# A change to a kernel

A Trainium2 kernel in raw Bass. Each change is traced through the code before it is run; then its result is given, and at the end why.

## The inputs

The reference program's inputs, by name, type and shape:

~~~text
L0_attn_x: float32 [2, 512, 256]
L0_attn_in_proj_w: float32 [10272, 256]
L0_attn_conv_w: float32 [6144, 1, 4]
L0_attn_conv_b: float32 [6144]
L0_attn_dt_bias: float32 [32]
L0_attn_A_log: float32 [32]
L0_attn_D: float32 [32]
L0_attn_norm_w: float32 [4096]
L0_attn_out_proj_w: float32 [256, 4096]
L0_ffn_expert_bias: float32 [8]
L0_ffn_gate_w: float32 [8, 256]
L0_ffn_w1: float32 [8, 128, 256]
L0_ffn_w2: float32 [8, 256, 128]
L0_ffn_w3: float32 [8, 128, 256]
L0_ffn_sw1: float32 [128, 256]
L0_ffn_sw2: float32 [256, 128]
L0_ffn_sw3: float32 [128, 256]
L0_c: float32 [2, 256]
L0_wmod: float32 [256, 1536]
L1_attn_Wq: float32 [128, 256]
L1_attn_Wk: float32 [128, 256]
L1_attn_Wv: float32 [256, 256]
L1_attn_Wo: float32 [256, 256]
L1_ffn_w_shared1: float32 [256, 176]
L1_ffn_w_shared2: float32 [176, 256]
L1_ffn_w1: float32 [8, 256, 176]
L1_ffn_w2: float32 [8, 176, 256]
L1_ffn_w_router: float32 [256, 8]
L1_c: float32 [2, 256]
L1_wmod: float32 [256, 1536]
~~~

## The kernel

This version passes the check below. Parts that the changes do not touch are left out, as marked.

~~~python
from contextlib import ExitStack
import concourse.bass as bass
from concourse import mybir
B, S, D = 2, 512, 256
T = B * S
P = 128
KT = D // P
NT = T // P
TB = S // P
H = 32
G = 8
NG = 8
HG = H // NG
LN_EPS = 1e-5
RMS_EPS = 1e-6
# ... lines 16 to 18 left out
FT = (E1, -(-E1 * HID1 // P))
SHARED = (1, 2)
RING = 4
K = 32
QG = 4
NQ = P // QG
OC = QG * 5
QB32 = 32
CQ = ((0, 0), (0, 1), (0, 2), (1, 0), (1, 1), (2, 0))
HS = 2 * QG
NS = P // HS
ROWS = len(CQ) * 2 * HS
# ... lines 31 to 33 left out
NEG = -3.0e38
# ... lines 35 to 37 left out
C_BLOCK = C_LOWER + E * E
C_IOTA = C_BLOCK + QG
CH = 8
PIECES = 3
def build_block(nc, io, stop=None):
# ... lines 43 to 46 left out
    with ctx:
        def sb(name, shape, dt=fp32):
            return ctx.enter_context(nc.sbuf_tensor(name, shape, dt))
        def sem(name):
            return ctx.enter_context(nc.semaphore(name))
        bank = [ctx.enter_context(nc.psum_tensor(f"bank{n}", [P, 512], fp32)) for n in range(8)]
        x_sb = sb("x_sb", [P, NT, D])
        acc = sb("acc", [P, NT, D])
        xT = sb("xT", [P, 4, S])
        hT = xT[:, :, :].rearrange("p (k c) s -> p k (c s)", k=KT)
        hTs = sb("hTs", [P, 2, KT, T], bf16)
        cst = sb("cst", [P, CST])
        ident, tri, ones = cst[:, 0:P], cst[:, P:2 * P], cst[:, 2 * P:3 * P]
        identb = sb("identb", [P, P], bf16)
        minusb = sb("minusb", [P, P], bf16)
# ... lines 62 to 68 left out
        stats = sb("stats", [P, NT, 6])
# ... lines 70 to 76 left out
        def sb(name, shape, dt=fp32):
            return scan.enter_context(nc.sbuf_tensor(name, shape, dt))
# ... lines 79 to 126 left out
        def sb(name, shape, dt=fp32):
            return later.enter_context(nc.sbuf_tensor(name, shape, dt))
# ... lines 129 to 145 left out
        uc = sb("uc", [P, 2, S])
# ... lines 147 to 152 stand in the diff
        wo = sb("wo", [P, KT, D])
        QP = B * PIECES * S
        qpr = sb("qpr", [P, QP + 2 * S])
        qp = qpr[:, 0:QP].bitcast(bf16).rearrange("p (b c s n) -> p b c s n", b=B, c=PIECES, s=2)
        qrest = qpr[:, QP:].rearrange("p (s n) -> p s n", s=2)
        qd = nc.dram_tensor("qd", (B, P, PIECES, 2, S), bf16, kind="Internal").ap()
        ksd = sb("ksd", [P, B + 2, S])
        ks, kd = ksd[:, 0:B], ksd[:, B:]
        wk = acc[:, :, :].rearrange("p t d -> p (t d)").rearrange("p (s n k) -> p s n k", s=2, n=2)
        hit = wk[:, :, 1, :]
        m8 = sb("m8", [P, 2, 2, 8])
        e8 = sb("e8", [P, 2, 8])
        ext = sb("ext", [P, B, 2])
        rk = hTs[:, 0].rearrange("p k t -> p (k t)").bitcast(fp32)[:, 0:2 * S].rearrange("p (a s) -> p a s", a=2)
        codes = sb("codes", [P, 2 * S])
        code = codes[:, 0:3 * S // 2].bitcast(bf16).rearrange("p (s n) -> p s n", s=3)
        cdT = codes[:, 3 * S // 2:].bitcast(bf16).rearrange("p (t h) -> p t h", t=TB)
        words = sb("words", [P, TB * PIECES * 2 * P])
        PV = words[:, :].bitcast(bf16).rearrange("p (t c w h) -> p t c w h", t=TB, c=PIECES, w=4)
# ... lines 172 to 180 stand in the diff
        Ex = sb("Ex", [P, 2, 4, S])
        O5 = sb("O5", [P, TB, P, 5])
        exf = Ex[:, 0].rearrange("p a b -> p (a b)")
        qr = Ex[:, 1].rearrange("p (b c) n -> p b c n", b=B)
# ... lines 185 to 189 left out
        pv1 = OH[:, TB - 1, 1].rearrange("p g h -> p (g h)").bitcast(fp32).rearrange("p (q n) -> p q n", q=4)
        def ends(n, words):
            return OHw[:, n:n + words]
        sums = (O5[:, :, :, :], ends(0, 5 * S).rearrange("p (t h c) -> p t h c", t=TB, c=5))
        v1 = hT[:, :, 0:S]
        qm = [hT[:, b, S:B * S].rearrange("p (t h) -> p t h", t=TB) for b in range(B)]
        nm, rden, att, attT, xo1 = ([], [], [], [], [])
# ... lines 197 to 203 left out
        other = ends(21 * S, S).rearrange("p (t h) -> p t h", t=TB)
# ... lines 205 to 237 left out
        QB, VB = (0, 1, 3, 4), (2, 5)
# ... lines 239 to 248 stand in the diff
        TILES = tuple([(b, pos) for b in range(B) for pos in range(FT[L])] for L in range(2))
        def last_tile(L, b):
            return max(m for m, (b0, _) in enumerate(TILES[L]) if b0 == b)
# ... lines 252 to 270 left out
        NWT = 11
        ROOT = 12
# ... lines 273 to 300 left out
        def _(sp):
# ... lines 302 to 361 left out
            def weight_rows(L, own_b):
                sp.wait_ge(q["cbT_done"], B * L + own_b + 1)
                own = slice(own_b * S, (own_b + 1) * S)
                sp.dma_start(cbd[L][:, own], room[L].cbT[:, own]).then_inc(q["d_cbd"], 16)
                sp.wait_ge(q["d_cbd"], 16 * (B * L + own_b + 1))
                for m in range(B * FT[L]):
                    b, pos, f = tile(L, m)
                    if b == own_b and pos >= SHARED[L]:
                        j = weighted(L, m) - 1
                        if j >= RING:
                            L0, m0 = weighted_tiles[j - RING]
                            if L0:
                                sp.wait_ge(q["fh_done"], hidden_tiles(1, m0))
                            else:
                                sp.wait_ge(q["fa_done"], j - RING + 1)
                        for e, p0, p1 in spans(L, f):
                            sp.dma_start(room[L].sS[p0:p1, j % RING, :], cbd[L, e, b * S:(b + 1) * S].partition_broadcast(p1 - p0))\
                                .then_inc(d_sw[j % RING], 16)
            rows = io["out"].rearrange("(t p) d -> p t d", p=P)
            def store(t0, t1):
                sp.dma_start(rows[:, t0:t1], x_sb[:, t0:t1, :]).then_inc(q["d_out"], 16)
            experts_load(0)
            sp.wait_ge(q["out_done"], TB * (N // HG))
# ... lines 385 to 395 stand in the diff
                    for sign in range(2):
                        row = (2 * m + sign) * HS
                        sp.dma_start(qst[row:row + HS, own, :],
                                     qd[b, :, piece, sign, :].rearrange("(g e) n -> e g n", e=HS)[:, own, :])\
                            .then_inc(d_qst[half], 16)
            for b in range(B):
                sp.wait_ge(q["a_qw"], b + 1)
# ... lines 403 to 409 stand in the diff
            for half in range(2):
                sp.wait_ge(q["a_PV"], NQ // 8 * (half + 1))
                query_rows(1, half)
# ... lines 413 to 415 left out
            sp.wait_ge(q["xf_done"], B + 1)
# ... lines 417 to 422 left out
        def _(pe):
# ... lines 424 to 445 left out
            def turned_rows(n, b, ft, out):
                pe.wait_ge(q["xh_done"], n * B + b + 1)
                for t in range(TB):
                    row = xh1[:, t, :] if n == 2 and b else acc[:, b * TB + t, :]
                    last = nc.tensor.transpose(out[:, t * P:(t + 1) * P], row[:, ft * P:(ft + 1) * P], ident)
                last.then_inc(q["tr_done"], 1)
# ... lines 452 to 692 left out
            def drain():
# ... lines 694 to 702 left out
                out_product(1, k, bank[DRAIN[1]])
# ... lines 704 to 709 stand in the diff
                def products(m):
# ... lines 711 to 717 left out
                    pe.wait_ge(q["fw_done"], (FT[0] if L else 0) + pos + 1)
# ... lines 719 to 733 left out
                def second_batch(m):
                    if m in (3, 4):
                        turned_rows(1, 1, m - 3, bank[1 + m])
                    if m == 5:
                        pe.wait_ge(q["hT_done"], 4 + 2 * KT)
# ... lines 739 to 744 stand in the diff
                        pe.wait_ge(q["a_attd"], 2)
                        for kt in range(KT):
                            turned_heads(1, kt, bank[(1, 3)[kt]]).then_inc(q["a_attT"], 1)
                    if m == 3:
                        for half in range(2):
                            pe.wait_ge(q["a_attc"], KT)
                            heads_out(1, half, bank[(1, 3)[half]]).then_inc(q["a_out"], 1)
# ... lines 752 to 778 left out
                for m in range(B * nf):
# ... lines 780 to 794 left out
# ... lines 795 to 848 stand in the diff
                    elif n < 2:
                        pe.wait_ge(q["a_b7c"], n) if n else pe.wait_ge(q["a_kt"], 8)
                        pe.wait_ge(q["a_att"], 1)
# ... lines 852 to 856 left out
                    elif n < 6:
                        pe.wait_ge(q["a_b7c"], 4) if n == 4 else pe.wait_ge(q["hT_done"], 13)
# ... lines 859 to 864 left out
# ... lines 865 to 902 stand in the diff
                    def spread(i, n):
                        j = 4 * n + i
                        c = NQ * b + j
# ... lines 906 to 958 left out
                    def turned_weights_of_keys(x):
# ... lines 960 to 962 left out
                        for e in range(NQ // 4):
                            own = KW[:, NQ // 4 * (x % 2) + e, :, :, :].rearrange("p m s h -> p (m s h)")
                            last = nc.tensor.transpose(cT_[0:ROWS, e * P:(e + 1) * P], own, identb[:])
                        last.then_inc(q["a_kwt"], 1)
# ... lines 967 to 973 stand in the diff
                    for side in range(2):
# ... lines 975 to 981 stand in the diff
# ... lines 982 to 1004 left out
        def _(act):
            act.wait_ge(q["d_c"], 16)
            nc.scalar.activation(sc[:], cT[:], ACT.Tanh, scale=0.5).then_inc(q["thc_done"], 1)
            def modulated(n, L, b, ft, rows):
                act.wait_ge(q["tr_done"], 4 * n + b * KT + ft + 1)
                nc.scalar.activation(hT[:, ft, b * S:(b + 1) * S], rows[:, :], ACT.Identity,
                                     bias=mods[:, L, 2 * (n % 2), ft, b:b + 1],
                                     scale=mods[:, L, 2 * (n % 2) + 1, ft, b:b + 1]).then_inc(q["hT_done"], 1)
# ... lines 1013 to 1192 left out
            for s in range(1, N + 2):
                scan_slot(s)
                if s == GATES[0] - 1:
                    act.wait_ge(q["c_bc"], 2 * B * G)
                    nc.scalar.activation(scb, sc[:, 0:KT * B].unsqueeze(2).to_broadcast([P, KT * B, P]), ACT.Copy)\
# ... lines 1198 to 1203 stand in the diff
                    act.wait_ge(q["rt_p"], b + 1)
                    nc.scalar.activation(room[L].pr[:, b * TB:(b + 1) * TB, :].rearrange("p t e -> p (t e)"), logits, ACT.Tanh,
                                         scale=0.5).then_inc(q["rt_act"], 1)
# ... lines 1207 to 1229 left out
                    act.wait_ge(q["fu"], tiles(L, m))
# ... lines 1231 to 1238 left out
                for m in range(B * nf):
                    hidden(m)
                    if L == 0 and m in (3, 4):
                        modulated(1, 0, 1, m - 3, bank[1 + m])
                    if L == 0 and m == 5:
# ... lines 1244 to 1249 stand in the diff
                        for kt in range(KT):
                            act.wait_ge(q["a_attT"], kt + 1)
                            nc.scalar.activation(attT[1][:, kt, :], bank[(1, 3)[kt]][:, :], ACT.Copy)\
# ... lines 1253 to 1260 left out
                    if L == 0 and m == 9:
                        act.wait_ge(q["out_done"], TB * (N // HG))
                        nc.scalar.activation(scb1, sc[:, KT * B:].unsqueeze(2).to_broadcast([P, KT * B, P]), ACT.Copy)\
# ... lines 1264 to 1335 stand in the diff
                        act.wait_ge(q["a_kwt"], 4 * b + x + 1)
                        nc.scalar.activation(KT_[:, NU * x:NU * (x + 1), :].rearrange("p e h -> p (e h)"),
                                             bank[TURNS[x]][:, :].bitcast(bf16)[0:ROWS, :], ACT.Copy)\
# ... lines 1339 to 1371 left out
        def _(dve):
            count = [0]
            def link(ins):
                count[0] += 1
                ins.then_inc(q["dve_seq"], 1)
                dve.wait_ge(q["dve_seq"], count[0])
# ... lines 1378 to 1381 left out
            def row_stats(b0, b1):
                for t in range(b0 * TB, b1 * TB):
                    last = nc.vector.bn_stats(stats[:, t, :], x_sb[:, t, :])
                link(last)
                row_spread(b0, b1)
            def row_spread(b0, b1):
                for t in range(b0 * TB, b1 * TB):
                    last = nc.vector.bn_aggr(mv[:, t, :], stats[:, t, :])
                link(last)
                part = slice(b0 * TB, b1 * TB)
                link(nc.vector.tensor_scalar(nwt[:, 2, part], mv[:, part, 1], LN_EPS, None, ALU.add))
# ... lines 1393 to 1410 left out
            def normal_rows(b0, b1, aside=None):
                for b in range(b0, b1):
                    for t in range(b * TB, (b + 1) * TB):
                        row = acc[:, t, :] if aside is None else aside[:, t - b0 * TB, :]
                        last = nc.vector.tensor_scalar(row, x_sb[:, t, :], mv[:, t, 0:1], rstd[:, t:t + 1],
                                                       ALU.subtract, ALU.mult)
                    last.then_inc(q["xh_done"], 1)
# ... lines 1418 to 1692 left out
            def joined_heads(b):
                hs = slice(P // 2, P)
                inverse(b, hs)
                for j in range(2):
                    last = nc.vector.copy_predicated(sums[b][:, :, hs, 2 + j],
                                                     qm[b][:, :, hs].bitcast(mybir.dt.uint32), sums[b][:, :, hs, j])
                link(last)
                for j in range(2):
# ... lines 1701 to 1706 stand in the diff
                    part = slice(b * TB, (b + 1) * TB)
# ... lines 1708 to 1769 left out
                def heads_ended(m):
# ... lines 1771 to 1787 left out
                        shares(1)
# ... lines 1789 to 1810 stand in the diff
                        dve.wait_ge(q["fh_done"], m - 1)
                    dve.wait_ge(q["fu"], tiles(0, m))
# ... lines 1813 to 1824 left out
                        dve.wait_ge(q["fu"], tiles(0, m))
# ... lines 1826 to 1833 left out
                def add_experts(b):
# ... lines 1835 to 1851 left out
                    dve.wait_ge(q["xf_done"], L * B + b + 1)
                for m in range(B * nf):
                    ahead = L == 0 and m + 1 < B * nf and tile(0, m + 1)[1] >= SHARED[0]
# ... lines 1855 to 1920 stand in the diff
                    if n < 2:
                        last = nc.vector.tensor_copy(attT[0][:, n, :], seventh)
# ... lines 1923 to 1935 stand in the diff
                    dve.wait_ge(q["a_cT"], b + 1)
                    nc.vector.tensor_copy(cdT.rearrange("p t h -> p (t h)"),
                                          bank[CB_[b]][:, :].bitcast(bf16)[:, 0:TB * P]).then_inc(q["a_cTc"], 1)
                    dve.wait_ge(q["a_cTc"], b + 1)
                def one_hots(b, side, k0, k1):
                    if b and side:
                        dve.wait_ge(q["a_pv"], 4 * (b + 1))
# ... lines 1943 to 2043 left out
        def _(pool):
# ... lines 2045 to 2113 left out
            for s in range(1, N + 2):
                scan_slot(s)
                if s == 1:
# ... lines 2117 to 2122 stand in the diff
                    f = (own + pos) % nf
# ... lines 2124 to 2148 left out
                for m in range(B * nf):
                    b, pos, _ = tile(L, m)
# ... lines 2151 to 2198 stand in the diff
            heads()
            low_halves(1, lambda: joined_heads(1))
def kernel(**inputs):
# ... lines 2202 to 2207 left out
    I, GN = H * P, G * P
# ... lines 2209 to 2247 left out
    wqk = np.stack([a("L1_attn_Wq").T, a("L1_attn_Wk").T]).reshape(2, KT, P, P).transpose(2, 0, 1, 3)
    wv = a("L1_attn_Wv").reshape(P, 2, D).transpose(2, 1, 0).reshape(KT, P, D).transpose(1, 0, 2)
# ... lines 2250 to 2262 left out
    io = {n: nc.dram_tensor(f"in_{n}", v.shape, mybir.dt.from_np(v.dtype), kind="ExternalInput").ap()
          for n, v in feeds.items()}
    io["out"] = nc.dram_tensor("out", (T, D), mybir.dt.float32, kind="ExternalOutput").ap()
# ... lines 2266 to 2268 left out
~~~

## The check

Each version is built for the chip and then run in the instruction-level simulator with its race detector on. The run must end, and the outputs must be finite and agree with the reference within bounds. A version can fail by a data race, a semaphore race, a deadlock, NaN or inf, wrong values, a read of memory that it has not written, or a refusal by the build. The simulator fills memory that was never written with NaN and refuses most reads of bytes that still belong to an earlier tile.

## Change 1, to the kernel above

~~~diff
--- before.py
+++ after.py
@@ -147,6 +147,7 @@
         later.close()
         def sb(name, shape, dt=fp32):
             return ctx.enter_context(nc.sbuf_tensor(name, shape, dt))
+        OH = sb("OH", [P, TB, 2, NQ, P], bf16)
         wqkv = sb("wqkv", [P, 2 * KT * P + KT * D])
         wqk = wqkv[:, 0:2 * KT * P].rearrange("p (m k n) -> p m k n", m=2, k=KT)
         wv = wqkv[:, 2 * KT * P:].rearrange("p (k n) -> p k n", k=KT)
@@ -172,9 +173,9 @@
         gat = sb("gat", [P, 2 * NQ, 2, QG])
         oc = sb("oc", [P, 2, S])
         qst = sb("qst", [ROWS, NS, S], bf16)
-        KT_ = sb("KT_", [ROWS, NQ, P], bf16)
+        ktv = sb("ktv", [P, 4 * S])
+        KT_ = ktv[0:ROWS, :].bitcast(bf16).rearrange("p (g n) -> p g n", n=P)
         sgn = sb("sgn", [P, S])
-        OH = sb("OH", [P, TB, 2, NQ, P], bf16)
         minus4 = sb("minus4", [P, QG])
         KW = sb("KW", [P, NQ // 2, len(CQ), 2, HS], bf16)
         VW = sb("VW", [P, NQ, QG, 5])
@@ -239,10 +240,11 @@
         DRAIN = (6, 7, 5, 4)
         OUT = ((6, 7), (4, 5))
         GB = (0, 4)
-        QA = (0, 7)
+        QA = (7, 7)
+        KA = (6, 1)
         TAKEN = (0, 3, 4, 1, 6, 7) + VB
         TURNS = (0, 3, 6, 7)
-        CB_ = (2, 7)
+        CB_ = (0, 7)
         GATES = (49, 51, 53)
         NU = NQ // 4
         ASIDE = ((4, 5), (2, 2.5, 3, 3.5, 6, 6.5, 8))
@@ -385,11 +387,10 @@
             weight_rows(0, 0)
             for kt in range(KT):
                 sp.dma_start(wm1[kt], io["wmod"][1, :, kt, :]).then_inc(q["d_wm"], 16)
-            weight_rows(0, 1)
-            sp.wait_ge(q["fu"], B * FT[0])
             sp.dma_start(wqk[:], io["wqk"]).then_inc(q["d_attn"], 16)
             sp.dma_start(wv[:], io["wv"]).then_inc(q["d_attn"], 16)
             sp.dma_start(wo[:], io["wo"]).then_inc(q["d_attn"], 16)
+            weight_rows(0, 1)
             def query_rows(b, half):
                 own = slice(NS // 2 * half, NS // 2 * (half + 1))
                 for m, (piece, _) in enumerate(CQ):
@@ -403,7 +404,6 @@
                 sp.dma_start(qd[b], qp[:, b]).then_inc(q["d_qd"], 16)
                 if b == 0:
                     sp.wait_ge(q["d_qd"], 16)
-                    sp.wait_ge(q["xf_done"], B)
                     for half in range(2):
                         query_rows(0, half)
             sp.wait_ge(q["d_qd"], 16 * B)
@@ -704,6 +704,28 @@
                 pe.wait_ge(q["yc_done"], N)
                 out_product(2, k, bank[DRAIN[2]])
             drain()
+            def keys_queries(b):
+                pe.wait_ge(q["hT_done"], 8 + KT * (b + 1))
+                hb = slice(b * S, (b + 1) * S)
+                for m in (1, 0):
+                    for kt in range(KT):
+                        last = nc.tensor.matmul(bank[(QA, KA)[m][b]][:, :], wqk[:, m, kt, :], hT[:, kt, hb],
+                                                start=kt == 0, stop=kt == KT - 1)
+                    last.then_inc(q["a_qk"], 1)
+            def values(b, half, out):
+                for t in range(2):
+                    tok = (b * TB + 2 * half + t) * P
+                    for kt in range(KT):
+                        last = nc.tensor.matmul(out[:, t * D:(t + 1) * D], hT[:, kt, tok:tok + P], wv[:, kt, :],
+                                                start=kt == 0 and t == 0, stop=kt == KT - 1,
+                                                skip_group_check=True)
+                return last
+            def turned_keys(b, m, out):
+                pe.wait_ge(q["a_kd"], 2 * b + m + 1)
+                for t in range(TB):
+                    last = nc.tensor.matmul(out[:, t * P:(t + 1) * P], kd[:, m, t * P:(t + 1) * P], ident,
+                                            is_transpose=True, start=t == 0, stop=True, skip_group_check=True)
+                return last
             def experts(L):
                 n0, nf = 2 * L + 1, FT[L]
                 w13n = 2 if L == 0 else 1
@@ -739,6 +761,23 @@
                         routes(0, 1, bank[4])
                     if m == 7:
                         turned_weights(0, 1, bank[5])
+                    if m == 12:
+                        for ft in range(KT):
+                            turned_rows(2, 0, ft, bank[6 + ft])
+                def heads_begun(m):
+                    if m == 12:
+                        pe.wait_ge(q["d_attn"], 48)
+                        keys_queries(0)
+                    if m == 13:
+                        pe.wait_ge(q["a_qkc"], 1)
+                        pe.wait_ge(q["a_qr"], 1)
+                        for half in range(2):
+                            last = values(0, half, bank[6 + half])
+                        last.then_inc(q["a_v"], 1)
+                    if m == 15:
+                        pe.wait_ge(q["a_pvs"], 2)
+                        for n in range(2):
+                            turned_keys(0, n, bank[6 + n]).then_inc(q["a_kT"], 1)
                 def heads_ended(m):
                     if m == 2:
                         pe.wait_ge(q["a_att"], 2)
@@ -795,54 +834,20 @@
                     if L and m == 0:
                         turned_weights(1, 0, bank[5])
                     rows_out(m)
+                    if L == 0:
+                        heads_begun(m)
             experts(0)
             def heads():
-                def keys_queries(b):
-                    pe.wait_ge(q["hT_done"], 8 + KT * (b + 1))
-                    hb = slice(b * S, (b + 1) * S)
-                    if b:
-                        pe.wait_ge(q["a_qkc"], 2 * b - 1)
-                    for m in (1, 0):
-                        for kt in range(KT):
-                            last = nc.tensor.matmul(bank[m or QA[b]][:, :], wqk[:, m, kt, :], hT[:, kt, hb],
-                                                    start=kt == 0, stop=kt == KT - 1)
-                        last.then_inc(q["a_qk"], 1)
-                def values(b, half, out):
-                    for t in range(2):
-                        tok = (b * TB + 2 * half + t) * P
-                        for kt in range(KT):
-                            last = nc.tensor.matmul(out[:, t * D:(t + 1) * D], hT[:, kt, tok:tok + P], wv[:, kt, :],
-                                                    start=kt == 0 and t == 0, stop=kt == KT - 1,
-                                                    skip_group_check=True)
-                    return last
-                def turned_keys(b, m, out):
-                    pe.wait_ge(q["a_kd"], 2 * b + m + 1)
-                    for t in range(TB):
-                        last = nc.tensor.matmul(out[:, t * P:(t + 1) * P], kd[:, m, t * P:(t + 1) * P], ident,
-                                                is_transpose=True, start=t == 0, stop=True, skip_group_check=True)
-                    return last
                 def turned_queries(b, out):
                     pe.wait_ge(q["a_qr"], b + 1)
                     for t in range(TB):
                         last = nc.tensor.transpose(out[:, t * P:(t + 1) * P], qr[:, b, 0, t * P:(t + 1) * P], ident)
                     return last
-                def less(out, words):
-                    return nc.tensor.matmul(out, minusb[:], words, start=False, stop=True, skip_group_check=True)
-                def less_piece(m, done):
-                    for n, qq in enumerate((2, 3, 0, 1)):
-                        pe.wait_ge(q[done], max(n + 1, 2))
-                        if qq < 2:
-                            last = less(bank[3 + qq][:, :].rearrange("p (t h) -> p t h", t=TB), PV[:, :, m, qq, :])
-                        else:
-                            for half in range(2):
-                                last = less(bank[5 + half][:, :].rearrange("p (t j h) -> p t j h", t=2, j=2)[:, :, qq - 2, :],
-                                            PV[:, 2 * half:2 * half + 2, m, qq, :])
-                        last.then_inc(q["a_p1"], 1)
                 def aside(b, n):
                     seventh = bank[7][:, :]
                     if b == 0:
                         if n:
-                            pe.wait_ge(q["a_pvs"], 2 + n)
+                            pe.wait_ge(q["a_pvs"], 6 + n)
                         else:
                             pe.wait_ge(q["a_kt"], 4)
                         last = turned_keys(1, n, seventh)
@@ -865,38 +870,25 @@
                 def turned_codes(b):
                     pe.wait_ge(q["a_code"], b + 1)
                     if b:
-                        pe.wait_ge(q["a_pvs"], 4)
+                        pe.wait_ge(q["a_pvs"], 8)
                     cT_ = bank[CB_[b]][:, :].bitcast(bf16)
                     for t in range(TB):
                         last = nc.tensor.transpose(cT_[:, t * P:(t + 1) * P], code[:, 2, t * P:(t + 1) * P], identb[:])
                     last.then_inc(q["a_cT"], 1)
-                for ft in range(KT):
-                    turned_rows(2, 0, ft, bank[ft])
-                pe.wait_ge(q["d_attn"], 48)
-                keys_queries(0)
-                pe.wait_ge(q["xf_done"], B)
-                for half in range(2):
-                    last = values(0, half, bank[5 + half])
-                last.then_inc(q["a_v"], 1)
+                pe.wait_ge(q["a_pvs"], 4)
                 for ft in range(KT):
                     turned_rows(2, 1, ft, bank[(2, 7)[ft]])
-                for m in range(2):
-                    turned_keys(0, m, bank[3 + m]).then_inc(q["a_kT"], 1)
                 keys_queries(1)
+                turned_codes(0)
                 pe.wait_ge(q["d_wm"], 32 + 16 * KT)
                 pe.wait_ge(q["scb_done"], 2)
                 pe.wait_ge(q["a_qkc"], 2)
                 for n in range(2):
                     gate_rows(lambda kt: wm1[kt], scb1, 3 * n + 2, bank[(2, 1)[n]])
-                less_piece(0, "a_p0")
                 pe.wait_ge(q["gm_done"], 4)
-                turned_codes(0)
-                less_piece(1, "a_p2")
-                pe.wait_ge(q["a_cTc"], 1)
                 for half in range(2):
                     last = values(1, half, bank[1 + half])
                 last.then_inc(q["a_v"], 1)
-                pe.wait_ge(q["a_pv"], 2)
                 for b in range(B):
                     turned_queries(b, bank[5 + b]).then_inc(q["a_qT"], 1)
                 for b in range(B):
@@ -967,7 +959,7 @@
                     pe.wait_ge(q["a_pv"], 4 * (b + 1))
                     pe.wait_ge(q["a_cTc"], b + 1)
                     if b:
-                        pe.wait_ge(q["a_pvs"], 4)
+                        pe.wait_ge(q["a_pvs"], 8)
                         pe.wait_ge(q["a_E"], NQ * b)
                         pe.wait_ge(q["a_oc"], NQ // 4 * b)
                         pe.wait_ge(q["a_O5"], NQ // 4 * b)
@@ -975,7 +967,7 @@
                         pe.wait_ge(q["a_oh"], 2 * b + side + 1)
                         for n in range(NQ // 4):
                             if b == 0 and side == 0 and TAKEN[n] == 1:
-                                pe.wait_ge(q["a_pvs"], 2)
+                                pe.wait_ge(q["a_pvs"], 6)
                             if b == 0 and side == 0 and TAKEN[n] == 6:
                                 pe.wait_ge(q["act_seq"], 3 + B)
                             for g4 in range(4):
@@ -1198,6 +1190,39 @@
                         .then_inc(q["scb_done"], 1)
                 if s - 1 in GATES[0:2]:
                     gate_copied(GATES.index(s - 1), bank[7])
+            def keys_queries(b):
+                act.wait_ge(q["a_qk"], 2 * b + 1)
+                nc.scalar.activation(ks[:, b, :], bank[KA[b]][:, :], ACT.Copy).then_inc(q["a_qkc"], 1)
+                act.wait_ge(q["a_qk"], 2 * b + 2)
+                for sign in range(2):
+                    nc.scalar.activation(qr[:, b, sign, :], bank[QA[b]][:, :], ACT.Relu, scale=1.0 - 2.0 * sign)
+                for sign in range(2):
+                    last = nc.scalar.activation(qp[:, b, 0, sign, :], bank[QA[b]][:, :], ACT.Relu,
+                                                scale=1.0 - 2.0 * sign)
+                last.then_inc(q["a_qr"], 1)
+            def shifted_keys(b):
+                for side in range(2):
+                    act.wait_ge(q["a_ext"], 2 * b + side + 1)
+                    if b:
+                        act.wait_ge(q["a_kT"], 2)
+                    nc.scalar.activation(kd[:, side, :], ks[:, b, :], ACT.Identity,
+                                         bias=ext[:, b, side:side + 1]).then_inc(q["a_kd"], 1)
+            def kept_values(row, qq, half, turned):
+                return nc.scalar.activation(
+                    row[:, half * 2 * P:(half + 1) * 2 * P].rearrange("p (t h) -> p t h", t=2),
+                    turned[:, :].rearrange("p (t j h) -> p t j h", t=2, j=2)[:, :, qq - 2, :], ACT.Copy)
+            def choice_starts(b):
+                act.wait_ge(q["a_qkc"], b + 1)
+                if b:
+                    act.wait_ge(q["a_code"], b)
+                nc.scalar.activation(wk[:, 0, 0, ::-1], ks[:, b, :], ACT.Copy).then_inc(q["tk0"], 1)
+                nc.scalar.activation(wk[:, 1, 0, :], ks[:, b, :], ACT.Copy, scale=-1.0).then_inc(q["tk1"], 1)
+            def values_kept(b, out, banks):
+                act.wait_ge(q["a_v"], b + 1)
+                for qq in (2, 3):
+                    for half in range(2):
+                        last = kept_values(out[qq - 2], qq, half, banks[half])
+                    last.then_inc(q["a_pvs"], 1)
             def experts(L):
                 n0, nf = 2 * L + 1, FT[L]
                 def gate(b, logits):
@@ -1244,6 +1269,22 @@
                         gate(1, bank[4][:, 0:TB * E])
                     if L == 0 and m == 7:
                         keep_weights(1, bank[5])
+                    if L == 0 and m == 12:
+                        act.wait_ge(q["modb_done"], 2)
+                        for ft in range(KT):
+                            modulated(2, 1, 0, ft, bank[6 + ft])
+                    if L == 0 and m == 13:
+                        keys_queries(0)
+                        choice_starts(0)
+                    if L == 0 and m == 14:
+                        values_kept(0, (ktv[:, 2 * S:3 * S], ktv[:, 3 * S:]), bank[6:8])
+                    if L == 0 and m == 15:
+                        shifted_keys(0)
+                    if L == 0 and m == 17:
+                        for n in range(2):
+                            act.wait_ge(q["a_kT"], n + 1)
+                            nc.scalar.activation(ktv[:, n * S:(n + 1) * S], bank[6 + n][:, :], ACT.Copy)\
+                                .then_inc(q["a_pvs"], 1)
                     if L and m == 0:
                         keep_weights(0, bank[5])
                     if L and m == 2:
@@ -1264,72 +1305,20 @@
                             .then_inc(q["scb_done"], 1)
             experts(0)
             def heads():
-                act.wait_ge(q["modb_done"], 2)
-                for ft in range(KT):
-                    modulated(2, 1, 0, ft, bank[ft])
-                def keys_queries(b):
-                    act.wait_ge(q["a_qk"], 2 * b + 1)
-                    nc.scalar.activation(ks[:, b, :], bank[1][:, :], ACT.Copy).then_inc(q["a_qkc"], 1)
-                    act.wait_ge(q["a_qk"], 2 * b + 2)
-                    for sign in range(2):
-                        nc.scalar.activation(qr[:, b, sign, :], bank[QA[b]][:, :], ACT.Relu, scale=1.0 - 2.0 * sign)
-                    for sign in range(2):
-                        last = nc.scalar.activation(qp[:, b, 0, sign, :], bank[QA[b]][:, :], ACT.Relu,
-                                                    scale=1.0 - 2.0 * sign)
-                    last.then_inc(q["a_qr"], 1)
-                def first_words(m, done):
-                    for n, qq in enumerate((2, 3, 0, 1)):
-                        if m:
-                            act.wait_ge(q["a_p1"], 4 * (m - 1) + max(n + 1, 2))
-                        elif qq < 2:
-                            act.wait_ge(q["a_kT"], qq + 1)
-                        else:
-                            act.wait_ge(q["a_v"], 1)
-                        if qq < 2:
-                            last = nc.scalar.activation(PV[:, :, m, qq, :],
-                                                        bank[3 + qq][:, :].rearrange("p (t h) -> p t h", t=TB), ACT.Copy)
-                        else:
-                            for half in range(2):
-                                last = nc.scalar.activation(
-                                    PV[:, 2 * half:2 * half + 2, m, qq, :],
-                                    bank[5 + half][:, :].rearrange("p (t j h) -> p t j h", t=2, j=2)[:, :, qq - 2, :], ACT.Copy)
-                        last.then_inc(q[done], 1)
-                keys_queries(0)
-                def shifted_keys(b):
-                    for side in range(2):
-                        act.wait_ge(q["a_ext"], 2 * b + side + 1)
-                        if b:
-                            act.wait_ge(q["a_kT"], 2)
-                        nc.scalar.activation(kd[:, side, :], ks[:, b, :], ACT.Identity,
-                                             bias=ext[:, b, side:side + 1]).then_inc(q["a_kd"], 1)
-                def kept_values(row, qq, half, turned):
-                    return nc.scalar.activation(
-                        row[:, half * 2 * P:(half + 1) * 2 * P].rearrange("p (t h) -> p t h", t=2),
-                        turned[:, :].rearrange("p (t j h) -> p t j h", t=2, j=2)[:, :, qq - 2, :], ACT.Copy)
                 def aside(n):
                     act.wait_ge(q["a_b7"], n + 1)
                     nc.scalar.activation(pv1[:, n, :], bank[7][:, :], ACT.Copy).then_inc(q["a_pvs"], 1)
-                shifted_keys(0)
                 for ft in range(KT):
                     modulated(2, 1, 1, ft, bank[(2, 7)[ft]])
-                first_words(0, "a_p0")
                 keys_queries(1)
                 for n in range(2):
                     gate_copied(2 + n, bank[(2, 1)[n]])
-                first_words(1, "a_p2")
-                first_words(2, "a_pv")
-                act.wait_ge(q["a_v"], 2)
-                for qq in (2, 3):
-                    for half in range(2):
-                        last = kept_values(v1[:, qq - 2, :], qq, half, bank[1 + half])
-                    last.then_inc(q["a_pvs"], 1)
+                values_kept(1, (v1[:, 0, :], v1[:, 1, :]), bank[1:3])
                 for b in range(B):
                     act.wait_ge(q["a_qT"], b + 1)
                     nc.scalar.activation(qm[b].rearrange("p t h -> p (t h)"), bank[5 + b][:, :], ACT.Sign)\
                         .then_inc(q["act_seq"], 1)
-                act.wait_ge(q["a_code"], 1)
-                nc.scalar.activation(wk[:, 0, 0, ::-1], ks[:, 1, :], ACT.Copy).then_inc(q["tk0"], 1)
-                nc.scalar.activation(wk[:, 1, 0, :], ks[:, 1, :], ACT.Copy, scale=-1.0).then_inc(q["tk1"], 1)
+                choice_starts(1)
                 act.wait_ge(q["a_qw"], B)
                 for b in range(B):
                     def weights_of_keys(x):
@@ -1701,6 +1690,48 @@
                     last = nc.vector.tensor_tensor(att[b][:, :, hs, j], sums[b][:, :, hs, 2 + j], rden[b][:, :, hs],
                                                    ALU.mult)
                 last.then_inc(q["a_attd"], 1)
+            tk = (q["tk0"], q["tk1"])
+            TK = 4 + 2 * (K // 8)
+            def extremes(b):
+                for side in range(2):
+                    dve.wait_ge(tk[side], TK * b + 1)
+                    if b:
+                        dve.wait_ge(q["a_ext"], 2 * b)
+                    nc.vector.max(e8[:, side, :], wk[:, side, 0, :]).then_inc(q["a_e8"], 1)
+                for side in range(2):
+                    dve.wait_ge(q["a_e8"], 2 * b + side + 1)
+                    nc.vector.tensor_scalar(ext[:, b, side:side + 1], e8[:, side, 0:1],
+                                            2.0 * side - 1.0, None, ALU.mult).then_inc(q["a_ext"], 1)
+            def next_eight(b, r, par):
+                for side in range(2):
+                    dve.wait_ge(tk[side], TK * b + 2 * r + 1)
+                    nc.vector.max(m8[:, side, par, :], wk[:, side, par, :]).then_inc(tk[side], 1)
+            def strike_eight(b, r, par):
+                for side in range(2):
+                    dve.wait_ge(tk[side], TK * b + 2 * r + 2)
+                    nc.vector.match_replace(wk[:, side, 1 - par, :], m8[:, side, par, :],
+                                            wk[:, side, par, :], NEG).then_inc(tk[side], 1)
+            def choice_ends(b, part):
+                done = TK * b + 1 + 2 * (K // 8)
+                for side in range(2):
+                    dve.wait_ge(tk[side], done + part)
+                    if part == 0:
+                        ins = nc.vector.tensor_scalar(hit[:, side, :], wk[:, side, 0, :], NEG, None, ALU.is_equal)
+                    elif part == 1:
+                        ins = nc.vector.tensor_tensor_scan(rk[:, side, :], hit[:, side, :], hit[:, side, :], 0.0,
+                                                           ALU.add, ALU.max)
+                    else:
+                        ins = nc.vector.scalar_tensor_tensor(out=code[:, side, :], in0=rk[:, side, :],
+                                                             scalar=float(side * K), in1=hit[:, side, :],
+                                                             op0=ALU.add, op1=ALU.mult)
+                    ins.then_inc(tk[side], 1)
+                if part == 2:
+                    for side in range(2):
+                        dve.wait_ge(tk[side], TK * (b + 1))
+                    if b:
+                        dve.wait_ge(q["a_cT"], b)
+                    nc.vector.tensor_tensor(code[:, 2, :], code[:, 0, ::-1], code[:, 1, :], ALU.add)\
+                        .then_inc(q["a_code"], 1)
             def experts(L):
                 n0, nf = 2 * L + 1, FT[L]
                 def scores(b):
@@ -1789,22 +1820,21 @@
                     if m in (11, 12):
                         clamp_gates(1, 1, (m - 11,))
                 def first_batch(m):
-                    if m in (11, 12):
-                        for t in (2 * m - 22, 2 * m - 21):
-                            last = nc.vector.bn_stats(stats[:, t, :], x_sb[:, t, :])
-                        link(last)
+                    if m == 10:
+                        row_stats(0, 1)
+                        row_roots(0, 1)
+                    if m == 11:
+                        normal_rows(0, 1)
+                    if m == 12:
+                        nc.vector.memset(KW[:], 0.0)
+                        link(nc.vector.tensor_scalar(minus4[:], block4, -1.0, None, ALU.mult))
                     if m == 13:
-                        row_spread(0, 1)
-                    if 13 <= m < 17:
-                        row_roots(0, 1, *((0, 1), (1, 4), (4, 8), (8, NWT))[m - 13])
-                    if m == 17:
-                        normal_rows(0, 1)
-                    if m in (9, 10):
-                        if m == 9:
-                            nc.vector.memset(KW[:], 0.0)
-                            link(nc.vector.tensor_scalar(minus4[:], block4, -1.0, None, ALU.mult))
-                        else:
-                            link(nc.vector.tensor_copy(VW[:, :, :, 4], block4.unsqueeze(1).to_broadcast([P, NQ, QG])))
+                        link(nc.vector.tensor_copy(VW[:, :, :, 4], block4.unsqueeze(1).to_broadcast([P, NQ, QG])))
+                    if m == 14:
+                        extremes(0)
+                    if m > 13:
+                        next_eight(0, m - 14, m % 2)
+                        strike_eight(0, m - 14, m % 2)
                 def scaled(m):
                     j, par = weighted(0, m) - 1, m % 2
                     if m > 1:
@@ -1855,66 +1885,19 @@
                     shared = tile(L, m)[1] < SHARED[L]
                     if ahead and not shared:
                         scaled(m + 1)
-                    if L == 0:
-                        first_batch(m)
                     hidden(m)
                     if L == 0 and m == 0:
                         gated_rows(1)
                     if ahead and shared:
                         scaled(m + 1)
                     (heads_ended if L else second_batch)(m)
-                    if m == last_tile(L, 0) + 2:
+                    if m == last_tile(L, 0) + 1 + L:
                         add_experts(0)
+                    if L == 0:
+                        first_batch(m)
                 add_experts(1)
             experts(0)
             def heads():
-                row_stats(1, B)
-                tk = (q["tk0"], q["tk1"])
-                TK = 4 + 2 * (K // 8)
-                def choice_starts():
-                    dve.wait_ge(q["a_qkc"], 1)
-                    nc.vector.tensor_copy(wk[:, 0, 0, ::-1], ks[:, 0, :]).then_inc(tk[0], 1)
-                    nc.vector.tensor_scalar(wk[:, 1, 0, :], ks[:, 0, :], -1.0, None, ALU.mult).then_inc(tk[1], 1)
-                def extremes(b):
-                    for side in range(2):
-                        dve.wait_ge(tk[side], TK * b + 1)
-                        if b:
-                            dve.wait_ge(q["a_ext"], 2 * b)
-                        nc.vector.max(e8[:, side, :], wk[:, side, 0, :]).then_inc(q["a_e8"], 1)
-                    for side in range(2):
-                        dve.wait_ge(q["a_e8"], 2 * b + side + 1)
-                        nc.vector.tensor_scalar(ext[:, b, side:side + 1], e8[:, side, 0:1],
-                                                2.0 * side - 1.0, None, ALU.mult).then_inc(q["a_ext"], 1)
-                def next_eight(b, r, par):
-                    for side in range(2):
-                        dve.wait_ge(tk[side], TK * b + 2 * r + 1)
-                        nc.vector.max(m8[:, side, par, :], wk[:, side, par, :]).then_inc(tk[side], 1)
-                def strike_eight(b, r, par):
-                    for side in range(2):
-                        dve.wait_ge(tk[side], TK * b + 2 * r + 2)
-                        nc.vector.match_replace(wk[:, side, 1 - par, :], m8[:, side, par, :],
-                                                wk[:, side, par, :], NEG).then_inc(tk[side], 1)
-                def choice_ends(b, part):
-                    done = TK * b + 1 + 2 * (K // 8)
-                    for side in range(2):
-                        dve.wait_ge(tk[side], done + part)
-                        if part == 0:
-                            ins = nc.vector.tensor_scalar(hit[:, side, :], wk[:, side, 0, :], NEG, None, ALU.is_equal)
-                        elif part == 1:
-                            ins = nc.vector.tensor_tensor_scan(rk[:, side, :], hit[:, side, :], hit[:, side, :], 0.0,
-                                                               ALU.add, ALU.max)
-                        else:
-                            ins = nc.vector.scalar_tensor_tensor(out=code[:, side, :], in0=rk[:, side, :],
-                                                                 scalar=float(side * K), in1=hit[:, side, :],
-                                                                 op0=ALU.add, op1=ALU.mult)
-                        ins.then_inc(tk[side], 1)
-                    if part == 2:
-                        for side in range(2):
-                            dve.wait_ge(tk[side], TK * (b + 1))
-                        if b:
-                            dve.wait_ge(q["a_cT"], b)
-                        nc.vector.tensor_tensor(code[:, 2, :], code[:, 0, ::-1], code[:, 1, :], ALU.add)\
-                            .then_inc(q["a_code"], 1)
                 def aside(n):
                     dve.wait_ge(q["a_b7"], len(ASIDE[0]) + n + 1)
                     seventh = bank[7][:, :]
@@ -1923,13 +1906,9 @@
                     else:
                         last = gated_heads(0, n - 2, seventh)
                     last.then_inc(q["a_b7c"], 1)
-                choice_starts()
-                extremes(0)
+                row_stats(1, B)
                 row_roots(1, B)
                 normal_rows(1, B, xh1)
-                for r in range(K // 8):
-                    next_eight(0, r, r % 2)
-                    strike_eight(0, r, r % 2)
                 for part in range(3):
                     choice_ends(0, part)
                 def codes_taken(b):
@@ -2117,6 +2096,54 @@
                     mask(3)
                 if s in (1, 2):
                     low_rows(FIRST + 1 + s)
+            count = [0]
+            def then(ins):
+                count[0] += 1
+                ins.then_inc(q["pool_seq"], 1)
+                pool.wait_ge(q["pool_seq"], count[0])
+            def joined_heads(b):
+                pool.wait_ge(q["a_mask"], b + 1)
+                hs = slice(0, P // 2)
+                own, opposite = qm[b][:, :, hs], nm[b][:, :, hs]
+                then(nc.gpsimd.tensor_tensor(own, own, rden[b][:, :, hs], ALU.mult))
+                then(nc.gpsimd.tensor_tensor(opposite, rden[b][:, :, hs], own, ALU.subtract))
+                for j in range(2):
+                    nc.gpsimd.tensor_tensor(att[b][:, :, hs, j], sums[b][:, :, hs, j], own, ALU.mult)
+                    then(nc.gpsimd.tensor_tensor(other[:, :, hs], sums[b][:, :, hs, 2 + j], opposite, ALU.mult))
+                    last = nc.gpsimd.tensor_tensor(att[b][:, :, hs, j], att[b][:, :, hs, j], other[:, :, hs], ALU.add)
+                    if j == 0:
+                        then(last)
+                last.then_inc(q["a_att"], 1)
+            def query_words(b, step):
+                if step == 0:
+                    pool.wait_ge(q["a_qr"], b + 1)
+                    then(nc.gpsimd.tensor_tensor(qrest[:], qr[:, b], qp[:, b, 0], ALU.subtract))
+                elif step == 1:
+                    then(nc.gpsimd.tensor_copy(qp[:, b, 1], qrest[:]))
+                else:
+                    nc.gpsimd.tensor_tensor(qp[:, b, 2], qrest[:], qp[:, b, 1], ALU.subtract).then_inc(q["a_qw"], 1)
+                    pool.wait_ge(q["a_qw"], b + 1)
+            def pieces(b, n, step):
+                qq = (2, 3, 0, 1)[n]
+                if b:
+                    row = pv1[:, qq, :] if qq < 2 else v1[:, qq - 2, :]
+                else:
+                    row = ktv[:, qq * S:(qq + 1) * S]
+                words = row.rearrange("p (t h) -> p t h", t=TB)
+                done = 4 * b + n + 1
+                if step == 0:
+                    pool.wait_ge(q["a_pvs"], done)
+                    nc.gpsimd.tensor_copy(PV[:, :, 0, qq, :], words).then_inc(q["a_p0"], 1)
+                elif step == 1:
+                    pool.wait_ge(q["a_p0"], done)
+                    nc.gpsimd.tensor_tensor(words, words, PV[:, :, 0, qq, :], ALU.subtract).then_inc(q["a_p1"], 1)
+                elif step == 2:
+                    pool.wait_ge(q["a_p1"], done)
+                    nc.gpsimd.tensor_copy(PV[:, :, 1, qq, :], words).then_inc(q["a_p2"], 1)
+                else:
+                    pool.wait_ge(q["a_p2"], done)
+                    nc.gpsimd.tensor_tensor(PV[:, :, 2, qq, :], words, PV[:, :, 1, qq, :], ALU.subtract)\
+                        .then_inc(q["a_pv"], 1)
             def low_halves(L, between=None):
                 nf, own = FT[L], FT[L] - SHARED[L]
                 def input_rows(pos):
@@ -2151,48 +2178,23 @@
                     if b == 0:
                         output_rows(pos)
                     hidden_rows(m)
+                    if L == 0 and 13 <= m < 16:
+                        query_words(0, m - 13)
+                    if L == 0 and m > 15:
+                        for step in range(2):
+                            pieces(0, 0, 2 * (m - 16) + step)
                     if b == 0 and pos + 3 < nf:
                         input_rows(pos + 3)
-            count = [0]
-            def then(ins):
-                count[0] += 1
-                ins.then_inc(q["pool_seq"], 1)
-                pool.wait_ge(q["pool_seq"], count[0])
-            def joined_heads(b):
-                pool.wait_ge(q["a_mask"], b + 1)
-                hs = slice(0, P // 2)
-                own, opposite = qm[b][:, :, hs], nm[b][:, :, hs]
-                then(nc.gpsimd.tensor_tensor(own, own, rden[b][:, :, hs], ALU.mult))
-                then(nc.gpsimd.tensor_tensor(opposite, rden[b][:, :, hs], own, ALU.subtract))
-                for j in range(2):
-                    nc.gpsimd.tensor_tensor(att[b][:, :, hs, j], sums[b][:, :, hs, j], own, ALU.mult)
-                    then(nc.gpsimd.tensor_tensor(other[:, :, hs], sums[b][:, :, hs, 2 + j], opposite, ALU.mult))
-                    last = nc.gpsimd.tensor_tensor(att[b][:, :, hs, j], att[b][:, :, hs, j], other[:, :, hs], ALU.add)
-                    if j == 0:
-                        then(last)
-                last.then_inc(q["a_att"], 1)
             def heads():
-                def source(qq):
-                    return (pv1[:, qq, :] if qq < 2 else v1[:, qq - 2, :]).rearrange("p (t h) -> p t h", t=TB)
-                def piece(m, done, out, n, qq):
-                    pool.wait_ge(q[done], 4 + n + 1)
-                    return nc.gpsimd.tensor_tensor(source(qq) if out is None else out, source(qq), PV[:, :, m, qq, :],
-                                                   ALU.subtract)
-                def rounded(m, done, n, qq):
-                    pool.wait_ge(q[done], (0, 8)[m] + n + 1)
-                    return nc.gpsimd.tensor_copy(PV[:, :, m, qq, :], source(qq))
-                for b in range(B):
-                    pool.wait_ge(q["a_qr"], b + 1)
-                    then(nc.gpsimd.tensor_tensor(qrest[:], qr[:, b], qp[:, b, 0], ALU.subtract))
-                    then(nc.gpsimd.tensor_copy(qp[:, b, 1], qrest[:]))
-                    nc.gpsimd.tensor_tensor(qp[:, b, 2], qrest[:], qp[:, b, 1], ALU.subtract).then_inc(q["a_qw"], 1)
-                    pool.wait_ge(q["a_qw"], b + 1)
+                for n in range(1, 4):
+                    for step in range(4):
+                        pieces(0, n, step)
+                for step in range(3):
+                    query_words(1, step)
                 pool.wait_ge(q["a_vw"], NQ // 4)
-                for n, qq in enumerate((2, 3, 0, 1)):
-                    rounded(0, "a_pvs", n, qq).then_inc(q["a_p0"], 1)
-                    piece(0, "a_p0", None, n, qq).then_inc(q["a_p1"], 1)
-                    rounded(1, "a_p1", n, qq).then_inc(q["a_p2"], 1)
-                    piece(1, "a_p2", PV[:, :, 2, qq, :], n, qq).then_inc(q["a_pv"], 1)
+                for n in range(4):
+                    for step in range(4):
+                        pieces(1, n, step)
                 pool.wait_ge(q["act_seq"], 3 + B)
                 joined_heads(0)
             low_halves(0)
~~~

### Trace

1. Hunks in order.
 - OH (TB·2·NQ·P bf16) moves from behind `sgn` to the first place after `later.close()`.
 - KT_ becomes a bf16 view of the new `ktv`.
 - QA becomes (7,7), KA=(6,1) is new, CB_ becomes (0,7).
 - SP: the wqk/wv/wo loads move ahead of `weight_rows(0, 1)` and lose the `fu` wait; `query_rows(0, ·)` loses the `xf_done` wait.
 - PE: the batch-0 head work moves into experts(0) at m=12, 13, 15 on banks 6, 7; `less_piece` goes; `a_pvs` thresholds rise by 4.
 - ACT: matching steps at m=12 to 15 and 17; `choice_starts` moves here from DVE; `first_words` goes.
 - DVE: add_experts(0) at m=9 instead of 10; stats, roots, rows at m=10, 11; extremes and top-8 rounds from m=14.
 - Pool: `query_words` and `pieces` replace `rounded`/`piece`, from m=13.

2. Space. KT_ took 32·128·2 = 8192 bytes per partition; `ktv` takes 4·512·4 = 8192. OH is only moved (4·2·32·128·2 = 65536 bytes). The total is unchanged, and KW, VW and Ex keep their addresses, since everything moved stands before them. KT_ covers partitions 0..95, from ROWS = 6·2·8 = 96: legal.

3. Does `wqkv` now land on a live buffer of experts(0)? The old load waited for `fu`, so its old place overlapped operands there. It now begins 64 KiB higher, and OH takes the old place. The contents of `later` (lines 129 to 145) are left out, so its size cannot be formed. OH itself is written by head work: the DVE one-hots follow `add_experts(1)`, and ACT's `pv1` copies follow `a_b7`, which PE signals behind all its matmuls of experts(0). No printed line shows an overlap with wqkv, qpr, ksd or ktv.

4. Trip counts. The old first_batch needed m=17 for `normal_rows(0, 1)`, so L=0 runs m=0..17 with nine tiles per batch. K//8 = 4 rounds: m=14..17 give r=0..3 with par 0,1,0,1, equal to r%2. Pool at m=16 runs steps 0, 1 of piece 0 and at m=17 steps 2, 3; heads does n=1..3. All trips are covered.

5. Banks 6, 7 at m=12. `OUT = ((6, 7), (4, 5))` gives batch 0 banks 6, 7, consistent with second_batch using 4, 5 at m=3..7. DVE reads batch 0's output in add_experts(0) at m=9, then row_stats at 10 and normal_rows at 11, which increments xh_done to 5. PE `turned_rows(2, 0, ft, bank[6 + ft])` waits for n·B+b+1 = 5. The overwrite is ordered behind the read.

6. Banks 6, 7 afterwards.
 - m=12: keys to 6 and queries to 7 wait for hT_done 8+2 = 10, the second `modulated`; both reads are finished.
 - m=13: values wait for `a_qkc` 1 (bank 6 read) and `a_qr` 1 (the last Relu of bank 7).
 - m=15: turned keys wait for `a_pvs` 2, from the two ACT groups at m=14.
 - After experts: `pe.wait_ge(q["a_pvs"], 4)` follows ACT's m=17 copies. Closed.

7. Is there a cycle?
 - PE m=12 needs DVE m=11, which first passes scaled(12) and so needs fu of tile 12. It works if products(12) is issued before second_batch(12); lines 780 to 794 are left out, so no cycle can be shown.
 - PE m=13 waits on ACT m=13 (`a_qkc`, `a_qr`), which needs only hidden(13) and PE's m=12 products.
 - ACT m=14 needs PE m=13. PE m=15 needs ACT m=15, which needs DVE extremes at m=14, which needs ACT m=13's tk.
 - Pool m=13 needs `a_qr` 1, after its own hidden_rows(13). SP's attention loads stand before the blocking `weight_rows(0, 1)`, so d_attn 48 is reachable.
 No printed wait points backward.

8. `wk` covers all of acc. wk[:,0,0] is rows t=0,1 and wk[:,1,0] is t=4,5. ACT writes them at m=13 after a_qkc 1, behind a_qk, hT_done 10 and tr_done 10, hence behind every turned_rows so far; batch 1's were at m=3, 4. DVE's first strikes write t=2,3 and 6,7 after tk, further along. Batch 1's rows go aside into xh1. add_experts' body is left out, but normal_rows overwriting acc for batch 0 before batch 1's sum ends suggests acc holds no sums. The tk total is 1+8+3 = 12 = TK, and batch 1 starts at 13 with `a_code` 1 waited.

9. `a_pvs`: batch 0 gives 1, 2 (values) and 3, 4 (keys); values_kept(1) gives 5, 6; ACT's aside gives 7, 8. PE waits 6+n = 7 before the second aside overwrites bank 7, 6 for TAKEN bank 1, and 8 for codes of batch 1. `pieces` waits 4b+n+1 with qq order 2,3,0,1, matching ACT's order. a_p0, a_p1, a_p2 and a_pv are now raised by Pool alone, four per batch.

10. KT_ over `ktv`: could ACT write KT_ while Pool still reads ktv? The KT_ copy waits for a_kwt; PE issues those transposes after its `a_pv` 4 wait, and the last Pool subtraction of each row raises a_pv. Ordered. PV's second batch still sits behind `a_vw`.

11. Bank 0 for codes: PE lost `pe.wait_ge(q["a_cTc"], 1)`, and TURNS[0] and TAKEN[0] are both 0. The kept `pe.wait_ge(q["a_cTc"], b + 1)` stands directly after the definition of turned_weights_of_keys, so every call follows it, and DVE's copy is done. Before that, only banks 1, 2, 5, 6, 7 are written.

12. Batch 1: keys go to bank 1 and queries to 7. Bank 7's modulated read is covered by hT_done 12; gate_rows into bank 1 wait for a_qkc 2; values(1) into 1, 2 wait for gm_done 4. Banks 5, 6 for queries: 5 was read by add_experts(1), before xh_done 6; 6 was freed by a_pvs 4. ACT's v1 overwrites batch-0 hT columns whose last PE reads precede a_v; qm follows a_qT, behind values(1).

13. Operands and names. Pool touches only SBUF; ACT's PSUM reads are fp32. `shifted_keys`, `kept_values`, `choice_ends` and `joined_heads` move outward, so later callers still find them. The Trainium skill's PSUM page makes same-bank access by two engines a collision; steps 5, 6, 9, 11 and 12 order the pairs they trace.

14. No fault was found in the printed lines. The riskiest new access is the early wqkv, ksd and ktv writing during experts(0), with the extent of `later` unseen; the riskiest bank reuse is bank 0, closed by the kept `a_cTc` wait. The forecast is a pass, with a race or a deadlock in the omitted lines as the remaining risk.

Verdict before the run: it passes the check (chance of passing: 73 in 100).

### Result

The version passed the check. It also gave the right result on a Trainium2 chip.

## Why change 1 passed

A near version failed with a data race:

~~~text
PsumBankConflict: PSUM bank conflict (core 0): PE WRITE(bank7) and the earlier Activation READ(bank7) both use PSUM bank 7, partitions 0-31, and nothing orders them: the earlier instruction is Activation instruction #1126 and engine PE is only synchronized with Activation instructions through #1124.
Prior Instruction I-8799 : ACT Activation wait:S[a_kT]>=2 out=[dt.float32@ktv_set+512:[[2048, 128], [1, 512]]] in=[dt.float32@bank7_set:[[512, 128], [1, 512]], 0, 1, 0] func=ActivationFunctionType.Copy  update:S[a_pvs]++1
[cut]
~~~

From that version to this one:

~~~diff
--- before.py
+++ after.py
@@ -876,4 +876,5 @@
                         last = nc.tensor.transpose(cT_[:, t * P:(t + 1) * P], code[:, 2, t * P:(t + 1) * P], identb[:])
                     last.then_inc(q["a_cT"], 1)
+                pe.wait_ge(q["a_pvs"], 4)
                 for ft in range(KT):
                     turned_rows(2, 1, ft, bank[(2, 7)[ft]])
~~~

The rule, from the PSUM skill page and the message, is that two engines must not access the same bank and quadrant unordered.

Batch 0's turned keys now sit in banks 6 and 7. ACT copies them at m=17 under `act.wait_ge(q["a_kT"], n + 1)`, and the second copy raises `a_pvs` to 4. PE then leaves experts(0) and runs `turned_rows(2, 1, ft, bank[(2, 7)[ft]])`, whose ft=1 writes bank 7. The wait inside `turned_rows` is for `xh_done` 6, raised by DVE. In the printed lines nothing that DVE has waited for by then stands behind ACT's copy, directly or through a chain of waits, so that wait says nothing of ACT's copy. Only `pe.wait_ge(q["a_pvs"], 4)` orders it.

The near version lacks exactly that line. Its message names ACT #1126, waiting on `a_kT`>=2, reading bank 7 into `ktv_set` and updating `a_pvs`: the n=1 copy. PE was synchronized with ACT only through #1124. The PE instruction is cut; it is likely the ft=1 transpose into bank 7.

The same wait also frees bank 6, through the n=0 copy, before `turned_queries` writes it for b=1.

The trace in hindsight. The forecast was right. Step 6 decided it: bank by bank it reaches "`pe.wait_ge(q["a_pvs"], 4)` follows ACT's m=17 copies", the line whose absence the near run punishes. Step 9's count (values 1, 2; keys 3, 4; then 5, 6; 7, 8) recounts correctly and makes 4 the right threshold.

No step that the verdict rests on is found false. Step 13 is loose in two places: the unchanged ACT copy into `KT_` reads PSUM as bf16 through `bitcast(bf16)`, which the PSUM page allows for reads, and Pool's `joined_heads` is moved up at the same level, not outward. Step 14 ranked bank 0 and the unseen extent of `later` above bank 7, though bank 7 is where the near version broke.

Step 3's overlap question and step 7's cycle question rested on left-out lines, and step 8's claim that acc holds no sums was a guess. The pass in the simulator and the right result on the chip settle these doubts for this version.

To carry over. When work of one phase is moved into an earlier one and reuses its PSUM banks, check at the phase's end that the next writer of each bank waits on the last reading engine's own semaphore; a wait on another engine orders that read only if that engine's signal stands behind the read, directly or through a chain of waits.
